# A change to a kernel

A Trainium2 kernel in raw Bass. Each change is traced through the code before it is run; then its result is given, and at the end why.

## The inputs

From the reference program:

~~~python
kernel_name = 'mk_hybrid_d4_jaxref_r8_c36e2b'
~~~

The reference program's inputs, by name, type and shape:

~~~text
L0_attn_a_hidden_states: float32 [2, 1024, 128]
L0_attn_a_Wq: float32 [128, 128]
L0_attn_a_Wk: float32 [128, 128]
L0_attn_a_Wv: float32 [128, 128]
L0_attn_a_Wb: float32 [4, 128]
L0_attn_a_conv_q_w: float32 [128, 4]
L0_attn_a_conv_k_w: float32 [128, 4]
L0_attn_a_conv_v_w: float32 [128, 4]
L0_attn_a_fir_short_filt: float32 [4, 32, 5]
L0_attn_a_fir_long_filt: float32 [4, 32, 64]
L0_attn_a_gate_W1: float32 [128, 144]
L0_attn_a_gate_b1: float32 [128]
L0_attn_a_gate_W2: float32 [4, 128]
L0_attn_a_gate_b2: float32 [4]
L0_attn_a_gate_copy_bias: float32 [4]
L0_attn_a_gate_log_temp: float32 [4]
L0_attn_a_o_norm_w: float32 [32]
L0_attn_a_Wo: float32 [128, 128]
L0_attn_b_W_in: float32 [512, 128]
L0_attn_b_conv_w: float32 [256, 4]
L0_attn_b_conv_b: float32 [256]
L0_attn_b_W_x: float32 [40, 256]
L0_attn_b_W_dt: float32 [256, 8]
L0_attn_b_b_dt: float32 [256]
L0_attn_b_A_log: float32 [256, 16]
L0_attn_b_D: float32 [256]
L0_attn_b_W_out: float32 [128, 256]
L0_ffn_ln_g: float32 [128]
L0_ffn_ln_b: float32 [128]
L0_ffn_abel_w: float32 [128, 128]
L0_ffn_abel_b: float32 [128]
L0_ffn_gate_w_moe: float32 [128, 8]
L0_ffn_gate_b_moe: float32 [8]
L0_ffn_w1: float32 [8, 128, 512]
L0_ffn_b1: float32 [8, 512]
L0_ffn_w2: float32 [8, 512, 128]
L0_ffn_b2: float32 [8, 128]
L0_ffn_gens: float32 [3, 128, 128]
L0_ffn_mix_w: float32 [256, 1]
L0_ffn_mix_b: float32 [1]
L1_attn_a_Wq: float32 [128, 128]
L1_attn_a_Wk: float32 [128, 128]
L1_attn_a_Wv: float32 [128, 128]
L1_attn_a_Wo: float32 [128, 128]
L1_attn_b_w_qk: float32 [128, 128]
L1_attn_b_w_v: float32 [128, 128]
L1_attn_b_w_out: float32 [128, 128]
L1_attn_b_b_out: float32 [128]
L1_attn_b_rotations: float32 [16, 8, 4]
L1_ffn_w1_w: float32 [512, 128]
L1_ffn_w1_s: float32 [512]
L1_ffn_w2_w: float32 [512, 128]
L1_ffn_w2_s: float32 [512]
L1_ffn_h1_w: float32 [512, 512]
L1_ffn_h1_s: float32 [512]
L1_ffn_h2_w: float32 [512, 512]
L1_ffn_h2_s: float32 [512]
L1_ffn_w3_w: float32 [128, 512]
L1_ffn_w3_s: float32 [128]
L2_attn_a_mu0: float32 [128]
L2_attn_a_W_x0: float32 [160, 128]
L2_attn_a_W_x2: float32 [128, 160]
L2_attn_a_x_bias: float32 [5, 128]
L2_attn_a_W_r: float32 [64, 128]
L2_attn_a_W_w1: float32 [64, 128]
L2_attn_a_W_w2: float32 [64, 64]
L2_attn_a_b_w2: float32 [64]
L2_attn_a_W_k: float32 [64, 128]
L2_attn_a_W_v: float32 [128, 128]
L2_attn_a_W_g: float32 [128, 128]
L2_attn_a_bonus: float32 [4, 16]
L2_attn_a_gn_weight: float32 [128]
L2_attn_a_gn_bias: float32 [128]
L2_attn_a_W_o: float32 [128, 128]
L2_attn_b_WQ: float32 [128, 128]
L2_attn_b_WK: float32 [128, 128]
L2_attn_b_WV: float32 [128, 128]
L2_ffn_router_w: float32 [128, 16]
L2_ffn_wg_r: float32 [16, 128, 32]
L2_ffn_wu_r: float32 [16, 128, 32]
L2_ffn_wd_r: float32 [16, 32, 128]
L2_ffn_wg_s: float32 [2, 128, 64]
L2_ffn_wu_s: float32 [2, 128, 64]
L2_ffn_wd_s: float32 [2, 64, 128]
L3_attn_a_queries_weight: float32 [128, 128]
L3_attn_b_Wq: float32 [128, 128]
L3_attn_b_bq: float32 [128]
L3_attn_b_Wk: float32 [128, 128]
L3_attn_b_bk: float32 [128]
L3_attn_b_Wv: float32 [128, 128]
L3_attn_b_bv: float32 [128]
L3_attn_b_Wo: float32 [128, 128]
L3_attn_b_bo: float32 [128]
L3_ffn_Wg: float32 [128, 8]
L3_ffn_W1: float32 [8, 128, 512]
L3_ffn_b1: float32 [8, 512]
L3_ffn_W2: float32 [8, 512, 128]
L3_ffn_b2: float32 [8, 128]
~~~

## The kernel

This version passes the check below. Parts that the changes do not touch are left out, as marked.

~~~python
from contextlib import ExitStack, contextmanager
import numpy as np
import concourse.bass as bass
from concourse import mybir
F32 = mybir.dt.float32
BF16 = mybir.dt.bfloat16
U32 = mybir.dt.uint32
ALU = mybir.AluOpType
ACT = mybir.ActivationFunctionType
AX = mybir.AxisListType
P = 128
D = 128
BATCH = 2
SEQ = 1024
NTOK = BATCH * SEQ
# ... lines 16 to 49 left out
def blk(i, n=BLK):
    return slice(i * n, (i + 1) * n)
# ... lines 52 to 62 left out
def layernorm(k, src, dst, gain=None, shift=None, beside=None):
    nc, PS = k.nc, k.PS
# ... lines 65 to 111 left out
def layernorm_twice(k, src, once, twice, gain, shift, beside=None):
    nc, PS = k.nc, k.PS
# ... lines 114 to 187 left out
def l3_ffn(k):
    nc, PS, W = k.nc, k.PS, k.W
    E, C, ST = 8, 4, CAP // P
    TILES, PAIRS = E * ST, 2 * NTILE
# ... lines 192 to 405 left out
                def take(e):
                    dve.wait_ge(y_ready, e + 1)
                    nc.vector.tensor_tensor(Y[:, e, :, :], PS[:, 4 + e % 2, 0:CAP].rearrange("p (a b) -> p a b", b=D),
                                            W["L3_ffn_b2"][:, e, :].unsqueeze(1).to_broadcast([P, ST, D]), ALU.add).then_inc(y_taken, 1)
# ... lines 410 to 437 left out
def expm_product(k):
    nc, PS, g = k.nc, k.PS, k.W["L0_ffn_gens"]
# ... lines 440 to 443 left out
    with ExitStack() as st:
# ... lines 445 to 447 left out
        SUM = [sb("ex_s0"), sb("ex_s1"), sb("ex_s2")]
# ... lines 449 to 534 left out
def l0_ffn(k):
    nc, PS, W = k.nc, k.PS, k.W
    E, C = 8, 4
    PAIRS, TB = 2 * NTILE, BLK // P
    TILES = 2 * NTOK // P + E - 1
# ... lines 540 to 545 left out
    with ExitStack() as st:
# ... lines 547 to 555 left out
        FIRST, COUNT, FULL = sb("mr_first", [P, E]), sb("mr_count", [P, E]), sb("mr_full", [P, E, NTILE])
        HELD, ENDS, BASE, ONES = sb("mr_held", [P, E]), sb("mr_ends", [P, E]), sb("mr_base", [P, 2, E]), sb("mr_ones", [P, E])
        PAST, OWNER = sb("mr_past", [P, TILES, E]), sb("mr_owner", [P, TILES])
        STEPS = sb("mr_steps", [P, 3, TILES], U32)
# ... lines 560 to 569 left out
        halves = lambda a: a.rearrange("p (a b) -> p a b", b=BLK)
# ... lines 571 to 833 left out
                def take(n):
                    step = nc.values_load(STEPS[0:1, 2, n:n + 1], engines=[mybir.EngineType.DVE], min_val=0, max_val=(E - 1) * D, skip_runtime_bounds_check_because=within)
                    dve.wait_ge(y_ready, n + 1)
                    nc.vector.tensor_tensor(Y[:, n, :], PS[:, 4 + n % 2, 0:P], b2[:, bass.ds(step, D)], ALU.add).then_inc(y_taken, 1)
# ... lines 838 to 885 left out
def l1_ffn(k):
    nc, PS, W = k.nc, k.PS, k.W
    C = 4
    layernorm(k, k.X, k.XN)
    with ExitStack() as st:
        S, HA, HB, G = (k.sbuf(st, "l1f_" + n, [P, C, BLK], F32) for n in ("S", "HA", "HB", "G"))
        UP_BANK = (5, 6, 7, 4)
        with stage(nc, "s_ready", "s_done", "up_ready", "a_done", "h1_ready", "h1_done", "h2_ready", "h2_done", "y_ready", "added") as (block, s_ready, s_done, up_ready, a_done, h1_ready, h1_done, h2_ready, h2_done, y_ready, added):
# ... lines 894 to 907 left out
                def first(b):
                    for c in range(C):
                        pe.wait_ge(s_done, C * b + c + 1)
                        for q in range(C):
                            pe.wait_ge(a_done, C * b + q + 1)
                            mm = nc.tensor.matmul(PS[:, c, :], W["L1_ffn_h1"][:, q, blk(c, P)], HA[:, q, :], start=(q == 0), stop=(q == C - 1))
                        mm.then_inc(h1_ready, 1)
# ... lines 915 to 934 left out
            def _(act):
# ... lines 936 to 941 left out
                def first(b):
                    for c in range(C):
                        act.wait_ge(h1_ready, C * b + c + 1)
                        if b and c == 0:
                            act.wait_ge(h2_ready, C * b)
                        nc.scalar.activation(HB[:, c, :], PS[:, c, :], ACT.Gelu, scale=W["L1_ffn_h1_s"][:, c:c + 1]).then_inc(h1_done, 1)
# ... lines 948 to 975 left out
def l2_ffn(k):
    nc, PS, W = k.nc, k.PS, k.W
    E, C, CUTS = 16, 4, 3
    STEPS, UPS, EARLY = NBLK * C, NBLK * (C + 1), 2 * (C + 1)
    ROWS = CUTS * E
    with ExitStack() as st:
# ... lines 982 to 990 left out
        G = sb("l2f_G", [P, 3, BLK])
# ... lines 992 to 1147 left out
HG = 4
NT = SEQ // P
# ... lines 1150 to 1154 left out
def head_attention(k, pre, causal):
    nc, PS, W = k.nc, k.PS, k.W
    HALF = NT // 2
    if causal:
        first = [(i, 0, min(i + 1, HALF) * P) for i in range(NT)] + [(i, BLK, (i + 1) * P) for i in range(HALF, NT)]
        first.sort()
        spans = [(j, j, NT) for j in range(NT)]
    else:
        first = [(i, max(i - 1, 0) * P, min(i + 2, NT) * P) for i in range(NT)]
# ... lines 1164 to 1176 left out
    SLOTS = 3
# ... lines 1178 to 1181 left out
    RAW = PLACE + SLOPES
    FULL = RAW + 3
# ... lines 1184 to 1190 left out
    with ExitStack() as st:
# ... lines 1192 to 1224 left out
        with ExitStack() as early:
# ... lines 1226 to 1271 left out
            with stage(nc, "proj", "v_proj", "high_done", "rest_done", "mid_done", "low_done", "v_out", "made") as (
# ... lines 1273 to 1318 left out
                def _(dve):
# ... lines 1320 to 1330 left out
                    def take_values(b):
                        dve.wait_ge(v_proj, b + 1)
                        src = PS[:, 6 + b % 2, :].rearrange("p (t h d) -> p t h d", t=HALF, h=16)
# ... lines 1334 to 1366 left out
        PT = sb("at_pt", [P, SLOTS, HG, BLK])
        OT, ON, OC = sb("at_ot", [P, 2, BLK]), sb("at_on", [P, BATCH, NT, P]), sb("at_oc", [P, 2, BLK])
        with stage(nc, "s_ready", "s_maxed", "padded", "m_turned", "own_d", "m_split", "st_ready", "exp_done", "pv_done",
# ... lines 1370 to 1374 left out
            def _(pe):
# ... lines 1376 to 1386 left out
                def score(u, x, t):
# ... lines 1388 to 1397 left out
                    rows = lane_rows(lane, RAW)
# ... lines 1399 to 1401 left out
                def mask(bank, at, kind, lane):
                    rows = lane_rows(lane, 64)
# ... lines 1404 to 1414 left out
                def score_turned(u, x, t):
# ... lines 1416 to 1422 left out
                    rows = lane_rows(lane, FULL)
# ... lines 1424 to 1623 left out
def l2b(k):
    nc, PS, W = k.nc, k.PS, k.W
# ... lines 1626 to 1632 left out
    UNITS, SLOTS = len(units), 3
    with ExitStack() as st:
# ... lines 1635 to 1637 left out
        V = sb("l2b_v", [P, BATCH * NT, P])
        ABOVE = sb("l2b_above", [P, P], BF16)
        Z = sb("l2b_z", [P, 2, HALF, SEQ], BF16)
        PT, SUM = sb("l2b_pt", [P, SLOTS, BLK]), sb("l2b_sum", [P, 2, BLK])
# ... lines 1642 to 1678 left out
        with stage(nc, "scores", "zeroed", "best_done", "own_d", "cut_done", "rows_turned", "rows_ready", "st_ready", "exp_done", "summed", "pv_done", "sum_ready", "log_done", "inverse_done", "scaled", "added") as (
# ... lines 1680 to 1683 left out
            out_bank = lambda u: 5 + u % 2
            @block.tensor
            def _(pe):
# ... lines 1687 to 1728 left out
                for p in range(UNITS + 1):
                    first, second = (asked[p] if p < UNITS else ()), (given[p - 1] if p else ())
# ... lines 1731 to 1774 left out
            def _(dve):
# ... lines 1776 to 1803 left out
                def rows(u):
# ... lines 1805 to 1830 left out
                for p in range(UNITS + 1):
                    first, second = (asked[p] if p < UNITS else ()), (given[p - 1] if p else ())
# ... lines 1833 to 1852 left out
def l3a(k):
    nc, PS, W = k.nc, k.PS, k.W
    with ExitStack() as st:
# ... lines 1856 to 1859 left out
        PT = sb("l3a_pt", [P, 2, 4, 4, P])
        S = sb("l3a_s", [P, P])
        TRI, HB, CMASK, RMASK = sb("l3a_tri", [P, P]), sb("l3a_hb", [P, P]), sb("l3a_cmask", [P, 4, P]), sb("l3a_rmask", [P, 4])
# ... lines 1863 to 1877 left out
        with stage(nc, "km_done", "proj", "q_done", "xm_done", "scored", "masked", "summed", "s_done", "out_ready", "added") as (block, km_done, proj, q_done, xm_done, scored, masked, summed, s_done, out_ready, added):
            @block.tensor
            def _(pe):
# ... lines 1881 to 1885 left out
                def scores(c):
# ... lines 1887 to 1890 left out
                    for s in range(4):
                        for g in range(4):
                            rows = slice(32 * g, 32 * g + 32)
# ... lines 1894 to 1902 left out
                def values(c):
                    pe.wait_ge(masked, 2 * c + 2)
                    pe.wait_ge(xm_done, c + 1)
                    for s in range(4):
                        for g in range(4):
                            rows = slice(32 * g, 32 * g + 32)
# ... lines 1909 to 1947 left out
            def _(dve):
# ... lines 1949 to 1955 left out
                def state(c):
# ... lines 1957 to 1977 left out
def l0b(k):
    nc, PS, W = k.nc, k.PS, k.W
# ... lines 1980 to 1982 left out
    with ExitStack() as st:
# ... lines 1984 to 1994 left out
        U = flat[:, 0:BATCH * 2 * (3 + SEQ)].rearrange("p (s h n) -> p s h n", s=BATCH, h=2)
# ... lines 1996 to 1999 left out
        wide = lambda a: PS[:, a:a + 2, :].rearrange("p a b -> p (a b)")
# ... lines 2001 to 2006 left out
        with stage(nc, "u_ready", "z_ready", "u_kept", "tapped", "z_done", "conv_done", "uc_done", "x_ready", "x_kept", "dt_ready", "abs_done", "exp_done", "ln_done", "rect_done", "dt_done", "b_stored", "own_a", "own_d") as (
# ... lines 2008 to 2049 left out
            def _(act):
                def take(b):
                    s, at = place(b)
                    for h in range(2):
                        act.wait_ge(u_ready, 2 * b + h + 1)
                        nc.scalar.activation(U[:, s, h, 3 + at.start:3 + at.stop], PS[:, 4 * (b % 2) + h, :], ACT.Identity).then_inc(u_kept, 1)
                        nc.scalar.activation(UC[:, s, h, at], PS[:, 4 * (b % 2) + h, :], ACT.Identity, scale=W[pre + "conv_w"][:, h, 3:4], bias=W[pre + "conv_b"][:, h:h + 1]).then_inc(tapped, 1)
                    for h in range(2):
                        act.wait_ge(z_ready, 2 * b + h + 1)
                        nc.scalar.activation(Z[:, s, h, at], PS[:, 4 * (b % 2) + 2 + h, :], ACT.Silu).then_inc(z_done, 1)
# ... lines 2060 to 2132 left out
        with stage(nc, "spread_0", "spread_1", "spread_2", "spread_3", "c_ready", "a_done", "bu_done", "scanned", "hc_done", "y_added", "y_kept", "d_done", "gated", "out_ready", "own_d") as (
# ... lines 2134 to 2183 left out
            def _(act):
                for u in range(UNITS):
                    s, n = u // NS, u % NS
                    for h in range(2):
# ... lines 2188 to 2190 left out
                        nc.scalar.activation(wide(6), DT[:, s, h, :], ACT.Exp, scale=A[:, h, n:n + 1]).then_inc(a_done, 1)
                        if m == 2 * NS:
                            for g in range(2):
                                act.wait_ge(y_added, 2 * NS - 1 + g)
                                nc.scalar.activation(YS[:, g, :], wide(2 * g), ACT.Identity).then_inc(y_kept, 1)
            @block.vector
            def _(dve):
                own = Link(dve, own_d)
                for u in range(UNITS):
                    for h in range(2):
# ... lines 2201 to 2205 left out
                        nc.vector.tensor_tensor_scan(HS, wide(6), BU[:, m % 3, :], 0.0, ALU.mult, ALU.add).then_inc(scanned, 1)
# ... lines 2207 to 2210 left out
                        nc.vector.tensor_tensor(HC[:, m % 3, :], HS, wide(4), ALU.mult).then_inc(hc_done, 1)
                for s in range(BATCH):
                    for h in range(2):
                        if s:
                            dve.wait_ge(y_added, 2 * UNITS - 1 + h)
                        y = wide(2 * h) if s else YS[:, h, :]
# ... lines 2217 to 2222 left out
def head_constants(k, pool, own, out, scale, size=32):
# ... lines 2224 to 2227 left out
def l2a(k):
    nc, PS, W = k.nc, k.PS, k.W
# ... lines 2230 to 2235 left out
    with ExitStack() as st:
# ... lines 2237 to 2239 left out
        V, VB, G = sb("rw_v", [P, NTOK]), sb("rw_vb", [P, NTOK]), sb("rw_g", [P, NTOK])
# ... lines 2241 to 2243 left out
        def rows(at, n):
            return arena[:, at * BLK:(at + n) * BLK]
        XX = rows(0, 10).rearrange("p (a i n) -> p a i n", a=2, i=KINDS)
        DX, XX0, XP, XP5, RU = (rows(10 + 2 * i, 2).rearrange("p (a n) -> p a n", a=2) for i in range(5))
        T64 = k.lnA[0:64, 0:2 * BLK].rearrange("p (a n) -> p a n", a=2)
        VS = [rows(2 * i, 2) for i in range(4)]
        KV = [rows(8 + 2 * i, 2) for i in range(3)]
        SR = [rows(14 + 2 * i, 2) for i in range(2)]
# ... lines 2252 to 2254 left out
        SQ, RS = (rows(2 * i, 2).rearrange("p (a n) -> p a n", a=2) for i in range(2))
        v_rows = nc.dram_tensor("rw_v_rows", (P, NTOK), F32).ap()
        wide = lambda a: PS[:, a:a + 2, :].rearrange("p a b -> p (a b)")
# ... lines 2258 to 2273 left out
        with stage(nc, "dx_done", "xx0_done", "xp_ready", "xp_done", "mu_ready", "mixed", "xx_done", "p_ready", "p_kept", "w2_ready", "e_done", "d_done", "ruk_done", "ho_ready", "vb_done", "stored") as (
# ... lines 2275 to 2283 left out
            def _(pe):
# ... lines 2285 to 2300 left out
                def project(b):
                    for n, (w, i, m) in enumerate((("W_w1", 1, 64), ("W_r2", 0, P), ("W_k2", 2, P), ("W_v", 3, P), ("W_g", 4, P))):
# ... lines 2303 to 2326 left out
            def _(act):
# ... lines 2328 to 2334 left out
                def keep(b):
                    for n, (dst, m, curve) in enumerate(((T64[:, b % 2, :], 64, ACT.Tanh), (RD[0:64, blk(b)], 64, ACT.Identity), (KT[:, blk(b)], 64, ACT.Identity), (V[:, blk(b)], P, ACT.Identity), (G[:, blk(b)], P, ACT.Identity))):
# ... lines 2337 to 2401 left out
        with stage(nc, "spread_0", "spread_1", "spread_2", "spread_3", "k_ready", "k_kept", "d_ready", "r_ready", "kv_done", "scanned", "sr_done", "o_added", "o_kept", "g_done", "own_d") as (
# ... lines 2403 to 2421 left out
            def _(pe):
                def lines(g, bank, part, src, ready):
                    s, h = g // HEADS, g % HEADS
                    for t in range(2):
                        mm = nc.tensor.matmul(PS[:, bank + t, :], SEL[part, h, :], src[:, s * SEQ + t * BLK:s * SEQ + (t + 1) * BLK], start=True, stop=True)
# ... lines 2427 to 2465 left out
            def _(act):
                def keep(g):
# ... lines 2468 to 2470 left out
                    nc.scalar.activation(KS[g % 2], wide(6), ACT.Identity).then_inc(k_kept, 1)
                def collect(s):
                    act.wait_ge(o_added, GROUPS * (s + 1))
                    nc.scalar.activation(O[:, s * SEQ:(s + 1) * SEQ], wide(0), ACT.Identity).then_inc(o_kept, 1)
                keep(0)
                keep(1)
                for s in range(BATCH):
                    nc.scalar.activation(G[:, s * SEQ:(s + 1) * SEQ], G[:, s * SEQ:(s + 1) * SEQ], ACT.Silu).then_inc(g_done, 1)
# ... lines 2479 to 2485 left out
            def _(dve):
# ... lines 2487 to 2489 left out
                for u in range(UNITS):
# ... lines 2491 to 2495 left out
                    nc.vector.tensor_tensor_scan(SS[u % 2], wide(2), KV[u % 3], 0.0, ALU.mult, ALU.add).then_inc(scanned, 1)
# ... lines 2497 to 2500 left out
                    nc.vector.tensor_tensor(SR[u % 2][:, 1:], SS[u % 2][:, 0:SEQ - 1], wide(4)[:, 1:], ALU.mult).then_inc(sr_done, 1)
                dve.wait_ge(sr_done, UNITS)
        with stage(nc, "centered", "squared", "var_ready", "log_done", "root_done", "normed", "gated", "y_ready", "added") as (
# ... lines 2504 to 2546 left out
            def _(dve):
                def norm(b):
# ... lines 2549 to 2551 left out
                    nc.vector.scalar_tensor_tensor(out=O[:, blk(b)], in0=O[:, blk(b)], scalar=W[pre + "gn_bias"], in1=G[:, blk(b)], op0=ALU.add, op1=ALU.mult).then_inc(gated, 1)
# ... lines 2553 to 2561 left out
def l0a(k):
    nc, PS, W = k.nc, k.PS, k.W
    pre = "L0_attn_a_"
    CH, CHUNKS = 32, BLK // 32
    TURNS = NTOK // 64
    PADC, PADV = 3, 64
    PIECE, SLOTS = 4, 4
# ... lines 2569 to 2571 left out
    with ExitStack() as st:
# ... lines 2573 to 2575 left out
        UP, UPI, EYE = (sb("dl_" + n, [P, CH]) for n in ("up", "upi", "eye"))
# ... lines 2577 to 2580 left out
        ARENA = sb("dl_arena", [P, 27264])
        def part(at, *shape):
            n = int(np.prod(shape))
            v = ARENA[:, at:at + n]
            if len(shape) == 2:
                v = v.rearrange("p (a b) -> p a b", a=shape[0])
            if len(shape) == 3:
                v = v.rearrange("p (a b c) -> p a b c", a=shape[0], b=shape[1])
            return v
        MU = part(0, 2, NTOK)
        KA = part(4096, 2, NTOK)
        KBQ = part(8192, 2, NTOK)
        KK = part(12288, NTOK)
        VP = part(14336, 2, PADV + SEQ)
        XW = part(16512, TURNS, P)
        TAKEN = part(26752, 2, 2 * P)
# ... lines 2597 to 2606 stand in the diff
        QI = part(16512, 2, 2, PADC + SEQ)
        ROOT, VB = part(24704, 2, BLK), part(24704 + 2 * BLK, BLK)
        WV, TAPS = part(24704 + 3 * BLK, 4, P), part(26752, 4, P)
        BETA, SQ2 = (k.lnA[:, n * 2 * BLK:(n + 1) * 2 * BLK].rearrange("p (a b) -> p a b", a=2) for n in range(2))
        POW = k.lnA[:, :].rearrange("p (a b c) -> p a b c", a=2, b=2)
        PT = ARENA[:, 20608:20608 + 4096].rearrange("p (a b c d) -> p a b c d", a=2, b=2, c=2)
        def V(u):
            return VP[:, u // 2, PADV + u % 2 * BLK:PADV + (u % 2 + 1) * BLK]
        def layer_constants(pool, own):
            head_constants(k, pool, own, HS_[:, :], 1.0)
            own(pool.memset(HMASK[:, :], 1.0))
            own(pool.affine_select(out=HMASK[:, :], in_=HMASK[:, :], compare_op=ALU.is_ge, fill=0.0, base=0, pattern=[[-32, 4]], channel_multiplier=1))
            own(pool.affine_select(out=HMASK[:, :], in_=HMASK[:, :], compare_op=ALU.is_ge, fill=0.0, base=31, pattern=[[32, 4]], channel_multiplier=-1))
            def corner(dst, src):
                for h in range(4):
                    own(pool.tensor_copy(dst[blk(h, 32), :], src[blk(h, 32), blk(h, 32)]))
# ... lines 2623 to 2636 left out
        with stage(nc, "exp_done", "taps_spread", "p_ready", "in_done", "beta_done", "v_done", "tap_done", "silu_done", "squared", "sum_ready", "log_done", "root_done", "norm_done", "own_d") as (block, exp_done, taps_spread, p_ready, in_done, beta_done, v_done, tap_done, silu_done, squared, sum_ready, log_done, root_done, norm_done, own_d):
# ... lines 2638 to 2640 left out
            def _(pe):
                def project(u):
# ... lines 2643 to 2647 left out
                    def values():
# ... lines 2649 to 2652 left out
                        for j in (3, 2, 1, 0):
                            first = 0 if u % 2 else 3 - j
                            at = u * BLK - (3 - j)
                            mm = nc.tensor.matmul(PS[:, bank + 2, first:BLK], WV[:, j, :], k.XN[:, at + first:at + BLK], start=(j == 3), stop=(j == 0))
# ... lines 2657 to 2686 left out
            def _(act):
# ... lines 2688 to 2699 left out
                def silu(u):
                    for n, dst in enumerate((Q[:, blk(u)], KK[:, blk(u)])):
                        act.wait_ge(tap_done, CONVS * u + 6 + n + 1)
                        nc.scalar.activation(dst, dst, ACT.Silu).then_inc(silu_done, 1)
                def square(u):
                    for n, src in enumerate((Q, KK)):
# ... lines 2706 to 2708 left out
                        nc.scalar.activation(SQ2[:, n, :], src[:, blk(u)], ACT.Square).then_inc(squared, 1)
# ... lines 2710 to 2735 left out
            def _(dve):
                own = Link(dve, own_d)
                def conv(u):
                    w = W[pre + "conv"]
                    for j in range(4):
                        for n, dst in enumerate((Q[:, blk(u)], KK[:, blk(u)])):
# ... lines 2742 to 2749 left out
                def norm(u):
                    q, kk, kb = Q[:, blk(u)], KK[:, blk(u)], KB[:, blk(u)]
# ... lines 2752 to 2758 left out
                    nc.vector.transpose(VC[:, blk(u)], VB[:, :]).then_inc(norm_done, 1)
# ... lines 2760 to 2762 left out
                    nc.vector.transpose(KC[:, blk(u)], kk).then_inc(norm_done, 1)
                    dve.wait_ge(norm_done, NORMS * u + 4)
                    nc.vector.transpose(KBC[:, blk(u)], kb).then_inc(norm_done, 1)
# ... lines 2766 to 2778 left out
                own(nc.vector.tensor_tensor(TMP4[:, :], TMP4[:, :], HMASK[:, :], ALU.mult))
                own(nc.vector.tensor_reduce(CB[:, 4:5], TMP4[:, :], AX.X, ALU.add))
                own(nc.vector.tensor_tensor(TMP4[:, :], W[pre + "copy_bias"], HMASK[:, :], ALU.mult))
                own(nc.vector.tensor_reduce(CB[:, 3:4], TMP4[:, :], AX.X, ALU.add))
                own(nc.vector.tensor_tensor(TMP4[:, :], W[pre + "b2"], EYE[:, 0:4], ALU.mult))
                own(nc.vector.tensor_reduce(CB[:, 0:1], TMP4[:, :], AX.X, ALU.add))
                own(nc.vector.scalar_tensor_tensor(out=CB[:, 3:4], in0=CB[:, 3:4], scalar=DECAY, in1=EYE[:, 3:4], op0=ALU.mult, op1=ALU.mult))
                own(nc.vector.scalar_tensor_tensor(out=CB[:, 0:1], in0=CB[:, 0:1], scalar=CB[:, 3:4], in1=CB[:, 4:5], op0=ALU.add, op1=ALU.mult))
                norm(0)
                for u in range(1, NBLK):
                    if u + 1 < NBLK:
# ... lines 2790 to 2799 stand in the diff
            pair, second = order(u) // 2, order(u) % 2
            return pair * 2 * sum(table) + 2 * sum(table[:s]) + second * table[s] + table[s]
        with stage(nc, "made", "fixed", "copied", "turned", "window_done", "slot0_in", "slot1_in", "slot2_in", "slot3_in", "ks_ready", "s_done", "o_taken", "fir_ready", "fir_done", "stored0", "stored1", "back_in") as (block, made, fixed, copied, turned, window_done, slot0_in, slot1_in, slot2_in, slot3_in, ks_ready, s_done, o_taken, fir_ready, fir_done, stored0, stored1, back_in):
            slot_in = (slot0_in, slot1_in, slot2_in, slot3_in)
# ... lines 2804 to 2816 stand in the diff
                    if g >= SLOTS:
                        sp.wait_ge(fir_ready, g // 2 - 1)
                    sp.dma_start(RING[:, g % SLOTS, :, :], k.ins["fir_bank"][:, blk(g, PIECE * P)].rearrange("p (a b) -> p a b", a=PIECE)).then_inc(slot_in[g % SLOTS], 16)
                def store(i):
                    sp.wait_ge(fir_done, i + 1)
                    sp.dma_start(filtered[2 * i:2 * i + 2, :, :].rearrange("g p n -> p g n"), TAKEN[:, i % 2, :].rearrange("p (g n) -> p g n", g=2)).then_inc(stored[i % 2], 16)
                for g in range(SLOTS):
                    load(g)
                for i in range(2 * STEPS):
                    for g in (2 * i + SLOTS, 2 * i + SLOTS + 1):
# ... lines 2827 to 2829 left out
                for parity in stored:
                    sp.wait_ge(parity, 16 * STEPS)
                sp.wait_ge(fixed, 4 * sum(ON_DVE))
                sp.wait_ge(copied, 4 * sum(ON_ACT))
                for h in range(4):
                    sp.dma_start(FIR[rows[h], :, :, :].rearrange("g b a t -> g b (a t)"), filtered[:, rows[h], :].rearrange("g b n -> g b n")).then_inc(back_in, 16)
                sp.wait_ge(back_in, 16 * 4)
            @block.tensor
            def _(pe):
                def single(bank, left, right, n=CH):
                    for c in range(CHUNKS):
                        for h in rows:
                            mm = nc.tensor.matmul(PS[h, bank, blk(c, CH)], left[h, blk(c, CH)], right[h, blk(c, CH)], start=True, stop=True)
                    mm.then_inc(made, 1)
                def double(bank, left, right):
                    for c in range(CHUNKS):
                        for h in rows:
                            out = wide(bank)[h, blk(c, 2 * CH)].rearrange("p (a b) -> p a b", a=2)
# ... lines 2848 to 2856 stand in the diff
                    elif u % 2:
# ... lines 2858 to 2869 stand in the diff
                        double(lo, pt[:, 1, 1, :], MU[:, :, blk(u)])
                    else:
                        double(lo, pw[:, 1, :], KA[:, :, blk(u)])
                def windows(s):
                    if s >= 2:
                        pe.wait_ge(window_done, s - 1)
                    for j in range(4):
                        b = 4 * s + j
# ... lines 2878 to 2955 stand in the diff
                def take(i):
# ... lines 2957 to 2972 stand in the diff
                    return x[:, :].unsqueeze(1).to_broadcast([P, CHUNKS, CH])
# ... lines 2974 to 3031 stand in the diff
        EXP, MX = part(24704, 4, 4, 4), part(24768, 4, 4)
        WGT = part(24784, 4, 4, 4)
        with stage(nc, "sq_done", "s_ready", "msq_done", "st_done", "sta_done", "h_ready", "h_done", "l_ready", "lt_done", "t_ready", "shifted", "exp_done", "w_done", "b_ready", "wt_done", "x_ready", "x_taken", "o_done", "o2_done", "r_ready", "ln_done", "rr_done", "or_done", "y_ready", "y_done", "own_d") as (block, sq_done, s_ready, msq_done, st_done, sta_done, h_ready, h_done, l_ready, lt_done, t_ready, shifted, exp_done, w_done, b_ready, wt_done, x_ready, x_taken, o_done, o2_done, r_ready, ln_done, rr_done, or_done, y_ready, y_done, own_d):
            t64 = lambda x: x.rearrange("p (b t) -> p b t", t=64)
            TILES = BLK // P
            def source(u, n):
                return (FS[:, blk(u, 8), :], FL[:, blk(u, 8), :], t64(OD[:, blk(u)]), t64(V(u)))[n]
            LT4 = LT[:, :].rearrange("p (c t) -> p c t", t=P)
            logit = PS[:, 6, :].rearrange("p (c h j) -> p c h j", c=TILES, h=4)[:, :, :, 0:4]
            spread4 = lambda x: x[:, :, :].unsqueeze(3).to_broadcast([P, TILES, 4, 4])
# ... lines 3042 to 3236 left out
def l1b(k):
    nc, PS, W = k.nc, k.PS, k.W
    pre = "L1_attn_b_"
    NHEAD, NHASH, NBIN, HALF = 8, 8, 16, NT // 2
    ROUND = 1.5 * 2.0 ** 29
    UNITS, ITEMS, OWN_SLOTS = 2 * BATCH, HG * NT, 4
    MROW = 96
    with ExitStack() as st:
# ... lines 3245 to 3248 left out
        chunks = nc.dram_tensor("ls_chunks", (2 * BATCH, 2, 16, SEQ), BF16).ap()
# ... lines 3250 to 3265 left out
        def load(sp, u):
            b, r, s = u // 2, u % 2, u % 2
            tokens = blk(b, SEQ)
            for p, (qp, kp) in enumerate(PAIRS[16]):
                rows = slice(16 * p, 16 * p + 16)
                sp.dma_start(QX[rows, s, :, :], parts[0, qp, 64 * r:64 * r + 64, tokens].rearrange("(g d) t -> d g t", g=HG)).then_inc(LOADED[s], 16)
                sp.dma_start(KX[rows, s, :, :], parts[1, kp, 64 * r:64 * r + 64, tokens].rearrange("(g d) t -> d g t", g=HG)).then_inc(LOADED[s], 16)
        with ExitStack() as early:
# ... lines 3274 to 3314 left out
            with stage(nc, "q_ready", "q_done", "v_ready", "v_kept", "r_ready", "eq_done", "coded", "cd_done", "oh_done", "turned", "oht_kept", "squared", "sum_ready", "clamped", "root_done", "rk_done", "rk_wide", "spread_ready",
# ... lines 3316 to 3374 left out
                def _(act):
                    def take(b):
                        act.wait_ge(q_ready, b + 1)
                        if b >= 2:
                            act.wait_ge(r_ready, HALF * (b - 1))
                            act.wait_ge(kn_done, b - 1)
                        nc.scalar.activation(QC[:, b % 2, :], PS[:, 0, :], ACT.Identity).then_inc(q_done, 1)
                    def high(m, src):
                        if m >= 4:
                            act.wait_ge(STORED[m % 4], 48)
                        nc.scalar.activation(CUT3[:, m % 4, 0, :], src, ACT.Identity).then_inc(high_done, 1)
# ... lines 3386 to 3388 left out
                    for T in range(NTILE + 4):
                        b = T // HALF
                        if T == 0:
                            take(0)
# ... lines 3393 to 3459 left out
                def _(dve):
                    own = Link(dve, own_d)
                    def rest(m, src):
# ... lines 3463 to 3465 left out
                        nc.vector.tensor_tensor(REST[:, m % 2, :], src, CUT3[:, m % 4, 0, :], ALU.subtract).then_inc(rest_done, 1)
# ... lines 3467 to 3519 left out
        PT = [own_slots[:, n, :] for n in range(OWN_SLOTS)] + [k.XN[:, 0:SEQ], k.XN[:, SEQ:NTOK], k.lnA[:, 0:SEQ], k.lnA[:, SEQ:NTOK]]
        SLOTS = len(PT)
# ... lines 3522 to 3524 left out
        with stage(nc, "scanned", "base_ready", "based", "val_done", "bin_ready", "rows_ready", "rows_done", "away", "kh_done", "shifted", "qh_done", "s_ready", "pen_done", "s_free", "m_turned", "m_split",
# ... lines 3526 to 3530 left out
            wide = lambda bank: PS[:, bank:bank + 2, :].rearrange("p a n -> p (a n)")
            hashed = lambda n: (n // 8, (n % 8) // 2, n % 2)
            @block.tensor
            def _(pe):
# ... lines 3535 to 3558 left out
                def score(u, x):
# ... lines 3560 to 3577 left out
                    nc.tensor.matmul(PS[:, bank + i // HALF, blk(i % HALF, P)], I200[:, :], SELF[:, :], start=False, stop=True, skip_group_check=True).then_inc(s_ready, 1)
# ... lines 3579 to 3773 left out
            def _(sp):
# ... lines 3775 to 3782 left out
                def spread_chunks(u, pair):
                    sp.wait_ge(CHUNKED[pair], 16 * u)
                    for hh in range(2):
                        src = chunks[u, pair, 8 * hh:8 * hh + 8, :].unsqueeze(1).to_broadcast([8, NBIN, SEQ])
# ... lines 3787 to 3940 left out
    at = 0
# ... lines 3942 to 4008 left out
def program(nc, ins, out, first=0, last=16):
# ... lines 4010 to 4019 left out
        k.PS = st.enter_context(nc.psum_tensor("PS", [P, 8, BLK], F32))
# ... lines 4021 to 4121 left out
    bank = np.zeros((P, P, P), np.float32)
# ... lines 4123 to 4143 left out
        at = 0
# ... lines 4145 to 4163 left out
~~~

## The check

Each version is built for the chip and then run in the instruction-level simulator with its race detector on. The run must end, and the outputs must be finite and agree with the reference within bounds. A version can fail by a data race, a semaphore race, a deadlock, NaN or inf, wrong values, a read of memory that it has not written, or a refusal by the build. The simulator fills memory that was never written with NaN and refuses most reads of bytes that still belong to an earlier tile. The race detector takes semaphore waits and drains, with what follows from them, as order. Queue order serves between TensorE's matmuls and transposes, except in the row-tile case below; on another engine it does not order a compute instruction's write after an earlier compute instruction's read, whatever the distance. It also counts as data races, when nothing orders them, two engines on one PSUM bank and 32-partition quadrant, reads included; two matmuls from different row tiles of one tiling mode into one bank and quadrant; and two Pool instructions in which different Q7 cores both read or both write the same 16 partitions, the cores being counted from each operand's start partition. A wait on an engine's compute instruction covers its earlier compute instructions. Most reads of SBUF or PSUM bytes last written under another tensor's name are refused, padding included.

## Change 1, to the kernel above

~~~diff
--- before.py
+++ after.py
@@ -2597,10 +2597,10 @@
         RING = part(24704, SLOTS, PIECE, P)
         SQUARE = part(24704, P)
         KBC, VC = MU[:, 0, :], MU[:, 1, :]
-        M, U = KBC, VC
+        OD, U = KBC, VC
         KC, AT = KA[:, 0, :], KA[:, 1, :]
         KB, Q = KBQ[:, 0, :], KBQ[:, 1, :]
-        G, OD, S = Q, KB, KK
+        M, G, S = KB, Q, KK
         FIR = part(20608, TURNS, 2, 64)
         FL, FS = FIR[:, :, 0, :], FIR[:, :, 1, :]
         filtered = nc.dram_tensor(pre + "filtered", (TURNS, P, P), F32).ap()
@@ -2790,10 +2790,11 @@
                         conv(u + 1)
                     norm(u)
         STEPS = 8
-        PRODUCTS = (1, 1, 2, 2, 2, 1, 1, 1)
-        ON_DVE = (4, 1, 2, 2, 1, 1, 0, 2)
+        ON_DVE = (4, 1, 2, 2, 2, 1, 0, 2)
         ON_ACT = (0, 1, 1, 1, 1, 0, 2, 0)
+        ONE_EACH = (1,) * STEPS
         NSTATE = SEQ // CH
+        GROUP, LATER = 4, 8
         def order(u):
             return 2 * (u % 2) + u // 2
         def upto(table, u, s):
@@ -2804,13 +2805,10 @@
             stored = (stored0, stored1)
             wide = lambda a: PS[:, a:a + 2, :].rearrange("p a b -> p (a b)")
             rows = [slice(32 * h, 32 * h + 32) for h in range(4)]
-            state = PS[:, 7, 0:2 * CH]
             chunk = lambda b, n: slice(b * SEQ + n * CH, b * SEQ + (n + 1) * CH)
-            OUT, GROUP = 128, 4
-            def out_bank(i):
-                return 7 if i < CHUNKS // GROUP else i % 2
-            def out_at(i):
-                return OUT if i < CHUNKS // GROUP else 0
+            firs_at = lambda n: (n - LATER,) if 0 <= n - LATER < 2 * STEPS else ()
+            def carried(n):
+                return PS[:, 4 + n // GROUP % 2, :].rearrange("p (b j a i) -> p b j a i", b=2, j=GROUP, a=2)[:, :, n % GROUP, :, :]
             @block.sync
             def _(sp):
                 def load(g):
@@ -2848,9 +2846,9 @@
                             mm = nc.tensor.matmul(out, left[h, blk(c, CH)], right[h, :, blk(c, CH)], start=True, stop=True)
                     mm.then_inc(made, 1)
                 def build(u, s):
-                    lo, hi = 3 * (u // 2), 3 * (u // 2) + 2
+                    lo = 2 * (u // 2)
                     pw, pt = POW[:, u // 2], PT[:, u // 2]
-                    n = s - 1
+                    old = (s - 1) % 2
                     if s:
                         pe.wait_ge(fixed, upto(ON_DVE, u, s - 1))
                         pe.wait_ge(copied, upto(ON_ACT, u, s - 1))
@@ -2858,12 +2856,10 @@
                         pe.wait_ge(fixed, upto(ON_DVE, u - 1, STEPS - 1))
                     if s == 0:
                         double(lo, KK[:, blk(u)], KBQ[:, :, blk(u)])
+                    elif s == 1:
+                        single(lo, pw[:, 0, :], pt[:, 0, 0, :])
                     elif s <= 4:
-                        single(hi, pt[:, n % 2, 0, :], pw[:, n % 2, :])
-                        if s in (2, 3):
-                            double(lo, pw[:, n % 2, :], pt[:, n % 2, :, :])
-                        elif s == 4:
-                            single(lo, pw[:, n % 2, :], pt[:, n % 2, 1, :])
+                        double(lo, pw[:, old, :], pt[:, old, :, :])
                     elif s == 5:
                         single(lo, pw[:, 0, :], pt[:, 0, 1, :])
                     elif s == 6:
@@ -2878,78 +2874,72 @@
                         at = b % (TURNS // 2) * 64
                         mm = nc.tensor.transpose(PS[:, 6 + s % 2, blk(j, P)], VP[:, b // (TURNS // 2), at:at + P], k.ident[:, :])
                     mm.then_inc(turned, 1)
-                def outputs(n):
-                    i = n // GROUP
-                    if n % GROUP == 0 and i:
-                        if i < CHUNKS // GROUP:
-                            pe.wait_ge(o_taken, i)
-                        elif i >= CHUNKS // GROUP + 2:
-                            pe.wait_ge(o_taken, i - 1)
+                def corrections(n):
+                    if n % CHUNKS == 0:
+                        pe.wait_ge(fixed, upto(ON_DVE, 2 + n // CHUNKS, STEPS - 1))
+                        pe.wait_ge(copied, upto(ON_ACT, 2 + n // CHUNKS, STEPS - 1))
+                    if n % GROUP == 0 and n >= 2 * GROUP:
+                        pe.wait_ge(o_taken, n // GROUP - 1)
                     for b in range(2):
-                        at = out_at(i) + b * GROUP * CH + n % GROUP * CH
                         for h in rows:
-                            mm = nc.tensor.matmul(PS[h, out_bank(i), at:at + CH], U[h, chunk(b, n)], AT[h, chunk(b, n)], start=True, stop=(n == 0), skip_group_check=True)
-                        if n:
-                            for h in rows:
-                                mm = nc.tensor.matmul(PS[h, out_bank(i), at:at + CH], S[h, chunk(b, n)], G[h, chunk(b, n)], start=False, stop=True, skip_group_check=True)
+                            mm = nc.tensor.matmul(carried(n)[h, b, :, :], U[h, chunk(b, n)], KA[h, :, chunk(b, n)], start=True, stop=(n == 0), skip_group_check=True)
                     return mm
                 def chain(n):
-                    if n % CHUNKS == 0:
-                        pe.wait_ge(fixed, upto(ON_DVE, 2 + n // CHUNKS, STEPS - 1))
-                    if n == 0:
-                        pe.wait_ge(window_done, STEPS)
-                    else:
-                        pe.wait_ge(s_done, n)
-                    if n and n <= CHUNKS:
-                        outputs(n - 1)
+                    pe.wait_ge(s_done, n)
                     for b in range(2):
                         for h in rows:
-                            mm = nc.tensor.matmul(state[h, blk(b, CH)], KC[h, chunk(b, n)], U[h, chunk(b, n)], start=True, stop=(n == 0), skip_group_check=True)
-                        if n:
-                            for h in rows:
-                                mm = nc.tensor.matmul(state[h, blk(b, CH)], M[h, chunk(b, n)], S[h, chunk(b, n)], start=False, stop=True, skip_group_check=True)
+                            mm = nc.tensor.matmul(carried(n)[h, b, :, :], S[h, chunk(b, n)], KBQ[h, :, chunk(b, n)], start=False, stop=True, skip_group_check=True)
                     mm.then_inc(ks_ready, 1)
-                    if n > CHUNKS:
-                        outputs(n - 1)
+                    if n + 1 < NSTATE:
+                        corrections(n + 1)
+                def first():
+                    corrections(0).then_inc(ks_ready, 1)
+                    corrections(1)
                 def fir(i):
                     if i == 0:
                         pe.wait_ge(window_done, STEPS)
-                    else:
-                        pe.wait_ge(fir_done, i)
+                    if i >= 2:
+                        pe.wait_ge(fir_done, i - 1)
                     for g in (2 * i, 2 * i + 1):
                         pe.wait_ge(slot_in[g % SLOTS], 16 * (g // SLOTS + 1))
                         for c in range(PIECE):
-                            mm = nc.tensor.matmul(PS[rows[c], 6, blk(g % 2, P)], XW[:, :, c * 32 + g], RING[:, g % SLOTS, c, :], start=True, stop=True)
+                            mm = nc.tensor.matmul(PS[rows[c], 6 + i % 2, blk(g % 2, P)], XW[:, :, c * 32 + g], RING[:, g % SLOTS, c, :], start=True, stop=True)
                     mm.then_inc(fir_ready, 1)
                 for s in range(STEPS):
                     build(0, s)
                     build(2, s)
                     windows(s)
                 for s in range(STEPS):
-                    build(1, s)
-                    chain(2 * s)
-                    fir(2 * s)
-                    build(3, s)
-                    chain(2 * s + 1)
-                    fir(2 * s + 1)
-                for n in range(CHUNKS, NSTATE - 1):
+                    for half, u in enumerate((1, 3)):
+                        n = 2 * s + half
+                        build(u, s)
+                        if n:
+                            chain(n)
+                        else:
+                            first()
+                        for i in firs_at(n):
+                            fir(i)
+                for n in range(CHUNKS, NSTATE):
                     chain(n)
-                pe.wait_ge(s_done, NSTATE - 1)
-                outputs(NSTATE - 2)
-                outputs(NSTATE - 1).then_inc(ks_ready, 1)
+                    for i in firs_at(n):
+                        fir(i)
             @block.scalar
             def _(act):
                 def copy(u, s):
-                    lo, hi = 3 * (u // 2), 3 * (u // 2) + 2
-                    pw = POW[:, u // 2]
-                    first = upto(PRODUCTS, u, s) - PRODUCTS[s] + 1
-                    if s in (1, 2, 3, 4):
-                        act.wait_ge(made, first)
-                        nc.scalar.activation(pw[:, s % 2, :], PS[:, hi, :], ACT.Identity).then_inc(copied, 1)
+                    lo = 2 * (u // 2)
+                    pw, pt = POW[:, u // 2], PT[:, u // 2]
+                    if s in (0, 5, 7):
+                        return
+                    act.wait_ge(made, upto(ONE_EACH, u, s))
+                    if s == 1:
+                        nc.scalar.activation(pt[:, 1, 0, :], PS[:, lo, :], ACT.Identity).then_inc(copied, 1)
+                        return
+                    halves = wide(lo).rearrange("p (c a i) -> p c a i", a=2, i=CH)
                     if s == 6:
-                        act.wait_ge(made, first)
                         for a, out in enumerate((pw[:, 1, :], U[:, blk(u)])):
-                            nc.scalar.activation(out.rearrange("p (c i) -> p c i", i=CH), wide(lo).rearrange("p (c a i) -> p c a i", a=2, i=CH)[:, :, a, :], ACT.Identity, scale=0.5).then_inc(copied, 1)
+                            nc.scalar.activation(out.rearrange("p (c i) -> p c i", i=CH), halves[:, :, a, :], ACT.Identity, scale=0.5).then_inc(copied, 1)
+                    else:
+                        nc.scalar.activation(pt[:, s % 2, 0, :].rearrange("p (c i) -> p c i", i=CH), halves[:, :, 0, :], ACT.Identity).then_inc(copied, 1)
                 def window(s):
                     act.wait_ge(turned, s + 1)
                     nc.scalar.activation(XW[:, 4 * s:4 * s + 4, :], PS[:, 6 + s % 2, :].rearrange("p (a b) -> p a b", a=4), ACT.Identity).then_inc(window_done, 1)
@@ -2957,16 +2947,19 @@
                     act.wait_ge(fir_ready, i + 1)
                     if i >= 2:
                         act.wait_ge(stored[i % 2], 16 * (i // 2))
-                    nc.scalar.activation(TAKEN[:, i % 2, :], PS[:, 6, 0:2 * P], ACT.Identity).then_inc(fir_done, 1)
+                    nc.scalar.activation(TAKEN[:, i % 2, :], PS[:, 6 + i % 2, 0:2 * P], ACT.Identity).then_inc(fir_done, 1)
                 for s in range(STEPS):
                     copy(0, s)
                     copy(2, s)
                     window(s)
                 for s in range(STEPS):
-                    copy(1, s)
-                    take(2 * s)
-                    copy(3, s)
-                    take(2 * s + 1)
+                    for half, u in enumerate((1, 3)):
+                        copy(u, s)
+                        for i in firs_at(2 * s + half):
+                            take(i)
+                for n in range(CHUNKS, NSTATE):
+                    for i in firs_at(n):
+                        take(i)
             @block.vector
             def _(dve):
                 def m(x):
@@ -2974,58 +2967,51 @@
                 def c3(x):
                     return x.rearrange("p (c i) -> p c i", i=CH)
                 def fix(u, s):
-                    lo = 3 * (u // 2)
+                    lo = 2 * (u // 2)
                     pw, pt = POW[:, u // 2], PT[:, u // 2]
-                    first = upto(PRODUCTS, u, s) - PRODUCTS[s] + 1
                     half = lambda a: wide(lo).rearrange("p (c a i) -> p c a i", a=2, i=CH)[:, :, a, :]
+                    if s == 6:
+                        return
+                    if s == 1:
+                        dve.wait_ge(copied, upto(ON_ACT, u, 1))
+                        nc.vector.transpose(pw[:, 1, :], pt[:, 1, 0, :]).then_inc(fixed, 1)
+                        return
+                    dve.wait_ge(made, upto(ONE_EACH, u, s))
                     if s == 0:
-                        dve.wait_ge(made, first)
                         nc.vector.tensor_tensor(c3(pt[:, 0, 0, :]), half(0), m(UP), ALU.mult).then_inc(fixed, 1)
                         dve.wait_ge(fixed, upto(ON_DVE, u, 0) - 3)
                         nc.vector.transpose(pw[:, 0, :], pt[:, 0, 0, :]).then_inc(fixed, 1)
                         nc.vector.tensor_tensor(c3(AT[:, blk(u)]), half(1), m(UPI), ALU.mult).then_inc(fixed, 1)
                         nc.vector.tensor_tensor(c3(pt[:, 1, 1, :]), c3(pt[:, 0, 0, :]), m(EYE), ALU.add).then_inc(fixed, 1)
-                        return
-                    if s == 6:
-                        return
-                    if s == 1:
-                        dve.wait_ge(copied, upto(ON_ACT, u, 1))
-                        nc.vector.transpose(pt[:, 1, 0, :], pw[:, 1, :]).then_inc(fixed, 1)
-                        return
-                    dve.wait_ge(made, first + (1 if s <= 4 else 0))
-                    if s in (2, 3):
-                        nc.vector.tensor_copy(c3(pt[:, s % 2, 0, :]), half(0)).then_inc(fixed, 1)
+                    elif s <= 4:
                         nc.vector.tensor_tensor(c3(pt[:, s % 2, 1, :]), c3(pt[:, 1 - s % 2, 1, :]), half(1), ALU.add).then_inc(fixed, 1)
-                    elif s in (4, 5):
-                        nc.vector.tensor_tensor(pt[:, s % 2, 1, :], pt[:, 1 - s % 2, 1, :], PS[:, lo, :], ALU.add).then_inc(fixed, 1)
+                        dve.wait_ge(copied, upto(ON_ACT, u, s))
+                        nc.vector.transpose(pw[:, s % 2, :], pt[:, s % 2, 0, :]).then_inc(fixed, 1)
+                    elif s == 5:
+                        nc.vector.tensor_tensor(pt[:, 1, 1, :], pt[:, 0, 1, :], PS[:, lo, :], ALU.add).then_inc(fixed, 1)
                     else:
                         nc.vector.scalar_tensor_tensor(out=c3(M[:, blk(u)]), in0=half(0), scalar=-1.0, in1=m(EYE), op0=ALU.mult, op1=ALU.add).then_inc(fixed, 1)
                         nc.vector.tensor_tensor(c3(G[:, blk(u)]), c3(Q[:, blk(u)]), half(1), ALU.subtract).then_inc(fixed, 1)
                 def carry(n):
                     dve.wait_ge(ks_ready, n + 1)
-                    if n % GROUP == 0 and 0 < n <= CHUNKS:
-                        outs(n // GROUP - 1)
-                    s = S.rearrange("p (b t) -> p b t", b=2)[:, :, blk(n + 1, CH)]
-                    nc.vector.tensor_copy(s, state.rearrange("p (b t) -> p b t", b=2)).then_inc(s_done, 1)
-                    if n % GROUP == 1 and n > CHUNKS + 1:
-                        outs(n // GROUP - 1)
-                def outs(i):
-                    o = OD.rearrange("p (b t) -> p b t", b=2)[:, :, blk(i, GROUP * CH)]
-                    src = PS[:, out_bank(i), out_at(i):out_at(i) + 2 * GROUP * CH]
-                    nc.vector.tensor_copy(o, src.rearrange("p (b t) -> p b t", b=2)).then_inc(o_taken, 1)
+                    if n + 1 < NSTATE:
+                        s = S.rearrange("p (b t) -> p b t", b=2)[:, :, blk(n + 1, CH)]
+                        nc.vector.transpose(s, carried(n)[:, :, 0, :]).then_inc(s_done, 1)
+                    if n % GROUP == GROUP - 1:
+                        i = n // GROUP
+                        o = OD.rearrange("p (b t) -> p b t", b=2)[:, :, blk(i, GROUP * CH)]
+                        src = PS[:, 4 + i % 2, :].rearrange("p (b j a i) -> p b j a i", b=2, j=GROUP, a=2)[:, :, :, 1, :]
+                        nc.vector.tensor_copy(o.rearrange("p b (j i) -> p b j i", j=GROUP), src).then_inc(o_taken, 1)
                 for s in range(STEPS):
                     fix(0, s)
                     fix(2, s)
                 for s in range(STEPS):
-                    fix(1, s)
-                    carry(2 * s)
-                    fix(3, s)
-                    carry(2 * s + 1)
-                for n in range(CHUNKS, NSTATE - 1):
+                    for half, u in enumerate((1, 3)):
+                        fix(u, s)
+                        carry(2 * s + half)
+                for n in range(CHUNKS, NSTATE):
                     carry(n)
-                dve.wait_ge(ks_ready, NSTATE)
-                outs(NSTATE // GROUP - 1)
-        POWERS = ARENA[:, 0:8192].rearrange("p (a b c d) -> p a b c d", a=2, b=2, c=4)
+        POWERS = ARENA[:, 2048:10240].rearrange("p (a b c d) -> p a b c d", a=2, b=2, c=4)
         SQ, AB = POWERS[:, 0], POWERS[:, 1]
         H1, PR = part(10240, 4, BLK), part(12288, 4, BLK)
         STA, LT, MSQ, OM, O, O2, RR, WT = (part(16512 + n * BLK, BLK) for n in range(8))
~~~

### Trace

1. Hunks in order.
- Aliases: `OD, U = KBC, VC` and `M, G, S = KB, Q, KK`. M and OD swap places.
- Tables: `PRODUCTS` goes, `ONE_EACH` comes, `ON_DVE[4]` goes from 1 to 2, `GROUP, LATER = 4, 8`.
- `state` and `out_bank` go. `carried(n)` uses banks 4/5, and `firs_at` delays fir by 8 steps.
- `build`: `lo = 2*(u//2)` (banks 0-1, 2-3), one product per step, `hi` gone.
- `corrections`, `chain`, `first` replace `outputs` and `chain`. `fir` alternates banks 6/7.
- ACT `copy` now reads bank lo into `pt[:, s%2, 0]`. `take` alternates banks.
- DVE `fix` transposes pt to pw. `carry` transposes PSUM into S and copies to OD.
- `POWERS` moves to `ARENA[:, 2048:10240]`.

2. Counts. PE increments `made` once per build (s=0 double, 1 single, 2-4 double, 5 single, 6 and 7 double), which matches `ONE_EACH`. DVE `fixed` per step is 4, 1, 2, 2, 2, 1, 0, 2, matching `ON_DVE` (sum 14). ACT `copied` is 0, 1, 1, 1, 1, 0, 2, 0, matching `ON_ACT` (sum 6). `order` gives u=0,2,1,3 → 0,1,2,3, the issue order on all three engines.

3. Steps s=0 and s=1, u=0. PE writes banks 0-1 and sets `made`=1. DVE reads both halves at s=0, and ACT returns early. PE at s=1 waits `fixed` ≥ 4 and writes bank 0, `made`=3. ACT waits `upto(ONE_EACH,0,1)` = 0+2+0+1 = 3 and reads `PS[:, lo, :]`. DVE `fix(0,1)` waits `copied` ≥ 1 and touches only SBUF. One reader at a time here, ordered by `fixed` and `made`.

4. Step s=2, u=0, lo=0. `double` writes `wide(0)`, with chunk c at columns 64c..64c+63, laid out (a=2, i=32). With 16 chunks, c=0..7 lie in bank 0 and c=8..15 in bank 1. Both halves a=0 and a=1 of every chunk therefore sit in the same bank, on all 128 partitions. `upto(ONE_EACH,0,2)` = 2·2+1 = 5.
- ACT: `act.wait_ge(made, upto(ONE_EACH, u, s))`, then `activation(pt[:, s % 2, 0, :]..., halves[:, :, 0, :], ACT.Identity)`, which reads banks 0 and 1.
- DVE: `dve.wait_ge(made, upto(ONE_EACH, u, s))`, then `tensor_tensor(c3(pt[:, s % 2, 1, :]), c3(pt[:, 1 - s % 2, 1, :]), half(1), ALU.add)`, which reads banks 0 and 1.

5. Does anything order those two reads? DVE's `wait_ge(copied, upto(ON_ACT, u, s))` (value 2·1+1 = 3) stands after the add and before the transpose only. The highest `copied` wait DVE has passed before the add is in `fix(2,1)`: `upto(ON_ACT,2,1)` = 2, ACT's s=1 copies. PE's waits before `build(0,2)` are `copied` ≥ 1, and `made`=5 follows from nothing later than ACT's s=1 work and `window` of earlier steps. In the other direction ACT waits only on `made` and `turned`. Its last `turned` wait is for `windows(1)`, which PE issued before `build(0,2)`, so it cannot follow DVE's s=2 add. Both reads are released by the same increment with no edge between them.

6. The Trainium skill, "PSUM — Partial Sum Buffer", states that any two engines on one bank × quadrant collide, a ScalarE read with a VectorE read included, even on disjoint columns. The check counts the same pair as a data race. In the passing code ACT read the separate bank `hi` while DVE read both halves of `lo`; that separation is what the change removes. The conflict arises first at u=0, s=2 and repeats at s=2, 3, 4 for every u, twelve times, on every schedule.

7. Anything met earlier? Build legality: `nc.vector.transpose(s, carried(n)[:, :, 0, :])` reads PSUM with a [P,2,32] view of strides 256 and 1 and writes a [P,2,32] SBUF view. VectorE may read PSUM; whether the builder takes this form for a transpose, the Trainium skill does not say. The matmul output `carried(n)[h, b, :, :]` is 64 contiguous fp32 columns in one bank (2·4·2·32 = 512), with the moving operand `KA[h, :, chunk]` of shape [32,2,32], the same form as `double`. The OD copy has three free dims and one PSUM input. No printed line breaks a stated rule.

8. Row tiles into banks 4/5: for each h the operands start at partition 32h and the output at 32h, so different row tiles write different quadrants. That closes the row-tile rule for `corrections` and `chain`.

9. Accumulation flags. `corrections(1)` issues b=0 then b=1, each `start=True`, into bank 4 on the same quadrants. The second clears the written-bits of the whole bank × quadrant, so the b=0 columns are clear when `chain(1)` arrives with `start=False`. That matmul overwrites U·KA for b=0 in place of adding to it. The old code closed each b's group before the next start. This gives wrong values for batch 0, and it is met in the second loop, well after step 4.

10. Banks 4/5 between PE and DVE. `first()` increments `ks_ready` on `corrections(0)` and then issues `corrections(1)` into bank 4 at once, while `carry(0)` waits `ks_ready` ≥ 1 and reads bank 4. No wait separates them, so this is a second bank conflict, repeating for every n with n and n+1 in one group. At n=4, `corrections(4)` goes to bank 5. At n=8, `o_taken` ≥ 1 guards the reuse of bank 4. This too lies in the second loop.

11. Progress. `corrections(0)` waits `fixed` ≥ `upto(ON_DVE,2,7)` = 28, reached in the first loop. `corrections(16)` is issued in `chain(15)` after `build(3,7)`, and waits for 56; DVE runs `fix(3,7)` before `carry(15)`, so it is met. `fir(i)` runs at n = i+8 for i=0..15, up to n=23, with `fir_done` ≥ i−1 guarding banks 6/7. No cycle appears in the printed waits. The load loop's lines 2827 to 2829 are left out.

12. Aliases. M = KB is written at s=7, after s=0 read KBQ, ordered through the `made`/`fixed` chain. OD = `MU[:,0]` is ARENA 0..2048; `carry(3)` writes tokens 0..127 of each batch, which belong to u=0 and 2, whose s=6 reads are done. `POWERS` at 2048..10240 now clears OD and ends at H1's start. The removed `window_done` wait in `chain(0)` guarded bank 7, now used after `windows` only by `fir`, where `fir(0)` waits `window_done` ≥ 8.

13. Weighing. The ACT/DVE read pair on banks 0-1 at u=0, s=2 is unordered on every schedule and comes first in execution. The PE/DVE conflict on bank 4 follows and is of the same class. The cleared written-bits would give wrong values only at the output comparison. A builder refusal of the PSUM transpose is possible but unsupported by any printed line. The version is expected to fail by a data race, a PSUM bank conflict.

Verdict before the run: it fails with a data race (chance of passing: 3 in 100).

### Result

The version failed with a data race.

~~~text
PsumBankConflict: PSUM bank conflict (core 0): Activation READ(PS) and the earlier DVE READ(PS) both use PSUM bank 0, partitions 0-31, and nothing orders them: the earlier instruction is DVE instruction #123 and engine Activation is only synchronized with DVE instructions through #121.
Prior Instruction I-3841 : DVE TensorTensor wait:S[made]>=5 out=[dt.float32@dl_arena_44_set+21120:[[27264, 128], [1, 512]]] in=[dt.float32@dl_arena_44_set+22144:[[27264, 128], [1, 512]], dt.float32@PS_set+32:[[4096, 128], [64, 16], [1, 32]]] op=AluOpType.add  update:S[fixed]++1
Current Instruction I-3727 : ACT Activation wait:S[made]>=5 out=[dt.float32@dl_arena_44_set+20608:[[27264, 128], [1, 512]]] in=[dt.float32@PS_set:[[4096, 128], [64, 16], [1, 32]], 0, 1, 0] func=ActivationFunctionType.Identity  update:S[copied]++1
~~~

## Trying a fix

Steps 4 to 6 found it: both instructions wait `S[made]>=5`, and DVE #123 (add) and Activation read bank 0, partitions 0-31; Activation is synchronized only through #121. The `copied` wait must precede the add. Steps 9 and 10 need separate banks for neighbouring steps and one start per bank.

~~~diff
--- before.py
+++ after.py
@@ -2809,5 +2809,5 @@
             firs_at = lambda n: (n - LATER,) if 0 <= n - LATER < 2 * STEPS else ()
             def carried(n):
-                return PS[:, 4 + n // GROUP % 2, :].rearrange("p (b j a i) -> p b j a i", b=2, j=GROUP, a=2)[:, :, n % GROUP, :, :]
+                return PS[:, 4 + n % 2, :].rearrange("p (b j a i) -> p b j a i", b=2, j=GROUP, a=2)[:, :, n // 2 % GROUP, :, :]
             @block.sync
             def _(sp):
@@ -2879,9 +2879,9 @@
                         pe.wait_ge(fixed, upto(ON_DVE, 2 + n // CHUNKS, STEPS - 1))
                         pe.wait_ge(copied, upto(ON_ACT, 2 + n // CHUNKS, STEPS - 1))
-                    if n % GROUP == 0 and n >= 2 * GROUP:
-                        pe.wait_ge(o_taken, n // GROUP - 1)
+                    if n % (2 * GROUP) < 2 and n >= 2 * GROUP:
+                        pe.wait_ge(o_taken, 2 * (n // (2 * GROUP)) - 1 + n % 2)
                     for b in range(2):
                         for h in rows:
-                            mm = nc.tensor.matmul(carried(n)[h, b, :, :], U[h, chunk(b, n)], KA[h, :, chunk(b, n)], start=True, stop=(n == 0), skip_group_check=True)
+                            mm = nc.tensor.matmul(carried(n)[h, b, :, :], U[h, chunk(b, n)], KA[h, :, chunk(b, n)], start=(b == 0), stop=(n == 0), skip_group_check=True)
                     return mm
                 def chain(n):
@@ -2985,6 +2985,6 @@
                         nc.vector.tensor_tensor(c3(pt[:, 1, 1, :]), c3(pt[:, 0, 0, :]), m(EYE), ALU.add).then_inc(fixed, 1)
                     elif s <= 4:
+                        dve.wait_ge(copied, upto(ON_ACT, u, s))
                         nc.vector.tensor_tensor(c3(pt[:, s % 2, 1, :]), c3(pt[:, 1 - s % 2, 1, :]), half(1), ALU.add).then_inc(fixed, 1)
-                        dve.wait_ge(copied, upto(ON_ACT, u, s))
                         nc.vector.transpose(pw[:, s % 2, :], pt[:, s % 2, 0, :]).then_inc(fixed, 1)
                     elif s == 5:
@@ -2998,9 +2998,9 @@
                         s = S.rearrange("p (b t) -> p b t", b=2)[:, :, blk(n + 1, CH)]
                         nc.vector.transpose(s, carried(n)[:, :, 0, :]).then_inc(s_done, 1)
-                    if n % GROUP == GROUP - 1:
-                        i = n // GROUP
-                        o = OD.rearrange("p (b t) -> p b t", b=2)[:, :, blk(i, GROUP * CH)]
-                        src = PS[:, 4 + i % 2, :].rearrange("p (b j a i) -> p b j a i", b=2, j=GROUP, a=2)[:, :, :, 1, :]
-                        nc.vector.tensor_copy(o.rearrange("p b (j i) -> p b j i", j=GROUP), src).then_inc(o_taken, 1)
+                    if n // 2 % GROUP == GROUP - 1:
+                        i = n // (2 * GROUP)
+                        o = OD.rearrange("p (b j q i) -> p b j q i", b=2, q=2, i=CH)[:, :, blk(i, GROUP), n % 2, :]
+                        src = PS[:, 4 + n % 2, :].rearrange("p (b j a i) -> p b j a i", b=2, j=GROUP, a=2)[:, :, :, 1, :]
+                        nc.vector.tensor_copy(o, src).then_inc(o_taken, 1)
                 for s in range(STEPS):
                     fix(0, s)
~~~

The add now follows the ACT read. `corrections(n + 1)` uses the other bank than `carry(n)`, and `s_done` covers the reuse; `o_taken` guards the grouped copies after steps 6, 7, 14, 15 and so on. One start clears the bits, so b=1 overwrites and `chain` then adds to both. New risks are the strided OD view, the changed `o_taken` counts and the PSUM transpose, whose values no run has yet tested. These are modest. Chance of passing: 80 in 100.

The patched version passed the check.

The pass confirms the four hunks together; none was tested alone, so the bank and start edits are not proven needed, and the patched version was not run on a chip. The patch cures the fault. It gives up the add's freedom to run before ACT's read; ACT waiting on `fixed` after the add would also serve, so "must precede the add" is too strong. Nor does step 10 need separate banks: holding `corrections(n + 1)` until `carry(n)` has read its bank would order the two as well. "One start per bank" is false: `for h in rows` issues four at each n, one per quadrant.

## Why change 1 failed

The rule comes from the check and from the Trainium skill, "PSUM — Partial Sum Buffer", which agree: two engines may not use one bank × quadrant at once, read against read included, whatever the columns. The original kernel was protected because ACT read the separate bank `hi` at these steps. On a chip, an overlap raises `PSUM_COLLISION` and readers mostly get wrong data.

The trace in hindsight. Steps 4 to 6 decided it, naming the pair, the bank and the count that the message prints. Step 7's doubt about `nc.vector.transpose(s, carried(n)[:, :, 0, :])` is settled for the build, since the failing version built with that line, and for the simulator, since the patched version passed with it; chip behaviour is not run. The failing run stopped before the faults of steps 9 and 10, and the patched version changes those lines together with the first fault's, so no run shows either fault alone. Step 11's no-cycle finding left the body of the load loop (lines 2827 to 2829) unseen, as it says; the patched version ran to its end.

To carry over. When a change splits the evacuation of one matmul result between ScalarE and VectorE, check whether the two reads share a PSUM bank × quadrant, even on disjoint columns. Where they do, check that a wait which follows from one engine's read stands before the other engine's PSUM read, not after it.
